# A change to a kernel

A Trainium2 kernel in raw Bass. Each change is traced through the code before it is run; then its result is given, and at the end why.

## The inputs

The reference program's inputs, by name, type and shape:

~~~text
r_x: float32 [1024, 2048]
ids: int32 [1024, 4]
tbl_0: float32 [1000000, 4]
tbl_1: float32 [10000, 4]
tbl_2: float32 [10000, 4]
tbl_3: float32 [100000, 4]
W_top1: float32 [2560, 512]
b_top1: float32 [512]
W_top2: float32 [512, 256]
b_top2: float32 [256]
W_top3: float32 [256, 1]
L0_rec_er_W1: float32 [2048, 2048]
L0_rec_er_b1: float32 [2048]
L0_rec_er_g1: float32 [2048]
L0_rec_er_be1: float32 [2048]
L0_rec_er_W2: float32 [2048, 2048]
L0_rec_er_b2: float32 [2048]
L0_rec_ei_W1: float32 [2048, 2048]
L0_rec_ei_b1: float32 [2048]
L0_rec_ei_g1: float32 [2048]
L0_rec_ei_be1: float32 [2048]
L0_rec_ei_W2: float32 [2048, 2048]
L0_rec_ei_b2: float32 [2048]
L0_rec_Wq_r: float32 [512, 512]
L0_rec_bq_r: float32 [512]
L0_rec_Wq_i: float32 [512, 512]
L0_rec_bq_i: float32 [512]
L0_rec_Wk_r: float32 [512, 512]
L0_rec_bk_r: float32 [512]
L0_rec_Wk_i: float32 [512, 512]
L0_rec_bk_i: float32 [512]
L0_rec_Wv_r: float32 [512, 512]
L0_rec_bv_r: float32 [512]
L0_rec_Wv_i: float32 [512, 512]
L0_rec_bv_i: float32 [512]
L0_rec_Wo_r: float32 [512, 512]
L0_rec_bo_r: float32 [512]
L0_rec_Wo_i: float32 [512, 512]
L0_rec_bo_i: float32 [512]
L0_rec_int_Wr: float32 [4, 512, 512]
L0_rec_int_Wi: float32 [4, 512, 512]
L0_rec_meas_Mr: float32 [512, 512]
L0_rec_meas_Mi: float32 [512, 512]
L0_rec_post_W: float32 [512, 512]
L0_rec_post_b: float32 [512]
L0_rec_post_g: float32 [512]
L0_rec_post_be: float32 [512]
~~~

## The kernel

This version passes the check below. Parts that the changes do not touch are left out, as marked.

~~~python
from contextlib import ExitStack
import concourse.bass as bass
import concourse.mybir as mybir
F32 = mybir.dt.float32
F32R = mybir.dt.float32r
BF16 = mybir.dt.bfloat16
U32 = mybir.dt.uint32
ACT = mybir.ActivationFunctionType
ALU = mybir.AluOpType
AX = mybir.AxisListType
P = 128
TOK = 1024
# ... lines 13 to 19 left out
TT = TOK // P
PARTITION = 224 * 1024 - 32
BT = 64
GB = P // N
SB = 8
KI = IN // P
KD = D // P
# ... lines 27 to 31 left out
TR = 8
COL_B2 = 4 * KI
COL_BC = 4 * KI + 2 * MT
COL_PG = COL_BC + 8 * KD
# ... lines 36 to 41 left out
def split3(mm, out, ahi, alo, bhi, blo, first, last, **more):
    mm(out, ahi, bhi, start=first, stop=False, **more)
    mm(out, ahi, blo, start=False, stop=False, **more)
    return mm(out, alo, bhi, start=False, stop=last, **more)
def zeroth(c):
    return isinstance(c, int) and c == 0
class Stage:
    def __init__(self, nc, tag):
        self.nc, self.tag, self.ctx, self.sems = nc, tag, ExitStack(), []
    def sb(self, name, shape, dt=F32):
        return self.ctx.enter_context(self.nc.sbuf_tensor(f"{self.tag}_{name}", shape, dt))
# ... lines 53 to 56 left out
    def sem(self, name):
        made = self.ctx.enter_context(self.nc.semaphore(f"{self.tag}_{name}"))
        self.sems.append(made)
        return made
# ... lines 61 to 63 left out
def phase_first_layers(nc, g):
    s = Stage(nc, "a")
    R, RW, HW = 3, 4, 256
    NM = 7
    X_OF = (((0, 0), (0, 1)), ((1, 0), (1, 1)), ((0, 0),), ((1, 1),), ((0, 1), (1, 1)), ((0, 0), (1, 1)), ((1, 0), (0, 0)))
# ... lines 69 to 92 left out
    with s.ctx:
        quads = (g.xraw, g.c11, g.c21, g.c22)
        x, wraw = g.x_all, g.w_ring
        hst = g.c21[:, :, :].rearrange("p a (b f) -> p (a b) f", b=2)
        hl = g.c11[:, :, :].rearrange("p (a b) (c f) -> p a (b c) f", a=2, c=4)
        hi = s.sb("hi", [P, R, 3 * W], F32R)
        lo = s.sb("lo", [P, R, 3 * W], F32R)
# ... lines 100 to 108 left out
        w_loaded = g.ring_in
# ... lines 110 to 207 left out
        def _(act):
# ... lines 209 to 216 left out
            def normalise(br, half, t):
                act.wait_ge(shift_done, 2 * br + half + 1)
                i = br * TT + half * TH + t
                for q in (2 * half, 2 * half + 1):
                    ins = act.activation(quads[q][:, t, :], quads[q][:, t, :], ACT.Identity, bias=shift[:, i:i + 1],
                                         scale=g.rstd[:, i:i + 1])
                ins.then_inc(normed, 1)
# ... lines 224 to 233 left out
            for st in range(STEPS):
# ... lines 235 to 241 left out
                else:
                    act.wait_ge(x_loaded[k], 32)
                    xs = x_block(k, *X_OF[m][0])
# ... lines 245 to 267 left out
            for j in range(2):
                src = g.h_scr[0, :, :, j * HW:j * HW + HW]
                act.dma_start(hl[:, j, :, :], src.rearrange("t p f -> p t f")).then_inc(g.h_loaded[j], 16)
        @block.vector
        def _(dve):
# ... lines 273 to 289 left out
            def low(st):
# ... lines 291 to 302 left out
                xs = sums[:, st % 2, 0:W] if len(X_OF[m]) == 2 else x_block(k, *X_OF[m][0])
# ... lines 304 to 325 left out
            def statistics(br, m, t):
                q = FINAL[m]
                dve.wait_ge(c_made, added(br * NM + m) + len(INTO[m]) * (t + 1))
                for c in range(2):
                    i = (quad_chunk(br, q) + c) * TT + quad_rows(q) + t
                    dve.bn_stats(g.stats[:, i:i + 1, :], quads[q][:, t, c * W:(c + 1) * W]).then_inc(stats_done, 1)
# ... lines 332 to 373 left out
        def _(pe):
            def pair(st, t):
                br, m, k = parts(st)
                p, r = br * NM + m, st % R
                if k == 0 and p > 0:
                    pe.wait_ge(c_made, added(p - 1) + len(INTO[(p - 1) % NM]) * (t + 1))
                rows = slice(t * P, (t + 1) * P)
                for c in range(2):
                    f = slice((1 + c) * W, (2 + c) * W)
                    ins = split3(pe.matmul, g.ps[:, 2 * t + c, :], hi[:, r, rows], lo[:, r, rows], hi[:, r, f], lo[:, r, f],
                                 k == 0 and FRESH[m], k == KH - 1, skip_group_check=not FRESH[m])
                if k == KH - 1:
                    ins.then_inc(bank_full, 1)
                elif t == TH - 1:
                    ins.then_inc(used, 1)
# ... lines 389 to 413 left out
def phase_second_layers(nc, g):
    s = Stage(nc, "b")
    R, RW, HW = 3, 4, 256
# ... lines 417 to 446 left out
    with s.ctx:
        quads = (g.xraw, g.c11, g.c21, g.c22)
        gr, wraw = g.x_all, g.w_ring
        hl = g.c11[:, :, :].rearrange("p (a b) (c f) -> p a (b c) f", a=2, c=4)
        hi = s.sb("hi", [P, R, 3 * W], F32R)
        lo = s.sb("lo", [P, R, 3 * W], F32R)
# ... lines 453 to 455 left out
        w_loaded, base = g.ring_in, g.ring_base
# ... lines 457 to 464 left out
        turned = s.sem("turned")
        gelu_done = s.sem("gelu_done")
        s_hi = s.sem("s_hi")
        s_split = s.sem("s_split")
# ... lines 469 to 491 left out
        def _(sp):
# ... lines 493 to 506 left out
            for st in range(ALL):
# ... lines 508 to 511 left out
                for i, (a, b) in enumerate(W_OF[m]):
# ... lines 513 to 516 left out
                    src = second_piece(g, br, k + KH * b, 4 * a + (0 if p is None else 2 * p), cs)
# ... lines 518 to 523 left out
            for e in range(2):
                for h in range(2):
                    src = g.s_scr[e, h].rearrange("c p k n b -> p c (k n b)")[:, 0:BT // GB, :]
                    sp.dma_start(sx[:, e, h, :, :, :].bitcast(F32).rearrange("p g k c -> p g (k c)"), src).then_inc(g.x_loaded[e], 16)
        @block.gpsimd
        def _(pool):
            def store(br, m):
                q = FINAL[m]
                done = br * 4 * len(FINAL) + 4 * list(FINAL).index(m)
                a, j = q // 2, q % 2
                for i in range(4):
                    for h, ready, src, sent in ((0, s_hi, shi[:, i % 2, :], st_hi[i % 2]), (1, s_split, quarter(q, i), st_lo[q])):
                        pool.wait_ge(ready, done + i + 1)
                        c = CT * j + 4 * i
                        dst = g.s_scr[br, h, c:c + 4, :, 2 * a:2 * a + 2].rearrange("c p k n b -> p c (k n b)")
                        pool.dma_start(dst, (src.bitcast(F32) if h == 0 else src).rearrange("p (c x) -> p c x", c=4)).then_inc(sent, 16)
# ... lines 540 to 546 left out
        def _(act):
# ... lines 548 to 558 left out
            def load_h(br, j):
                src = g.h_scr[br * 4 + j // 2, :, :, (j % 2) * HW:(j % 2) * HW + HW]
                act.dma_start(hl[:, j % 2, :, :], src.rearrange("t p f -> p t f")).then_inc(h_loaded[j % 2], 16)
            def gelu(br, kt):
# ... lines 563 to 567 left out
                act.activation(gr[:, place(kt), :], g.ps[:, bank:bank + 2, :].rearrange("p a n -> p (a n)"), ACT.Gelu,
                               bias=g.cols[:, (2 * br + 1) * KI + kt:(2 * br + 1) * KI + kt + 1],
                               scale=g.cols[:, 2 * br * KI + kt:2 * br * KI + kt + 1]).then_inc(gelu_done, 1)
# ... lines 571 to 742 left out
        def _(pe):
# ... lines 744 to 771 left out
            def pair(st, t):
                br, m, p, k = parts(st)
                for f in (2 * t, 2 * t + 1):
                    if k == 0:
                        if m == 1 and f >= TH:
                            pe.wait_ge(c_made, begun(br, 1) - TH + (f - TH + 1))
                        elif m == 1:
                            pe.wait_ge(gelu_done, (br + 1) * KI)
                        elif m == 2:
                            pe.wait_ge(c_made, begun(br, 1) + f + 1)
                        else:
                            pe.wait_ge(c_made, begun(br, m - 1) + len(INTO[m - 1]) * (t + 1))
                    ins = product(st % R, f, f, k == 0, k == KH - 1, FRESH[m])
                    if k == KH - 1 and m == 1:
                        ins.then_inc(bank_full, 1)
                if k == KH - 1 and m > 1:
                    ins.then_inc(bank_full, 1)
                elif k < KH - 1 and t == TH - 1:
                    ins.then_inc(used, 1)
            for st in range(ALL):
# ... lines 792 to 805 left out
                elif not (m == 2 and k == KH - 1):
                    pe.wait_ge(split, st + 1)
                    for t in range(TH):
                        pair(st, t)
def phase_states(nc, g):
    s = Stage(nc, "s")
    NB = TOK // BT
    C = N * BT
    NG = BT // GB
    GH = NG * 2
    SG = GB // SB
    SC = N * SB
    NP = 8 * KD
    M_Q, M_K, M_V, M_O = 0, 2, 4, 6
    LAST_B = NB - 1
    LAST = TT - 1
    LEAST = 1e-34
    FLOOR = 2e-38
# ... lines 824 to 829 stand in the diff
        wraw = g.wraw
        turns = ExitStack()
        def sb_t(name, shape, dt=F32):
            return turns.enter_context(nc.sbuf_tensor(f"t_{name}", shape, dt))
# ... lines 834 to 866 left out
        sqr = s.sb("sqr", [P, 2, W])
# ... lines 868 to 874 left out
        def f32(ap):
            return ap.bitcast(F32)
# ... lines 877 to 882 stand in the diff
        zhi, zlo = whi[:, 25, :], wlo[:, 25, :]
        rhi, rlo = whi[:, 26, :], wlo[:, 26, :]
        z = sqi[:, 0, :]
        yt, yj = sqi[:, 1, 0:TOP2], sqi[:, 1, TOP2:]
        def turned(t, x):
            w = 18 + 3 * (t % 2) + x
            return whi[:, w, :], wlo[:, w, :]
# ... lines 890 to 917 left out
        w_loaded, w_hi, w_split = g.w_loaded, g.w_hi, g.w_split
# ... lines 919 to 923 left out
        multiplied = s.sem("multiplied")
# ... lines 925 to 928 left out
        newton = s.sem("newton")
        unit = s.sem("unit")
        chain = s.sem("chain")
# ... lines 932 to 937 stand in the diff
        folded = s.sem("folded")
        len_done = s.sem("len_done")
        len_inv = s.sem("len_inv")
        scaled = s.sem("scaled")
        stored = s.sem("stored")
        row_in = s.sem("row_in")
# ... lines 944 to 952 stand in the diff
        a_turned = s.sem("a_turned")
        a_hi = s.sem("a_hi")
# ... lines 955 to 985 left out
        M_RESTS = 2 * KD
        def rests(n):
            return n - min(max(n - 2 * NP, 0), M_RESTS)
        def last_home(i):
            return (ohi, olo)[i // 2][:, :, :, :].rearrange("p k e c -> p (k e c)")[:, (i % 2) * 2 * W:(i % 2 + 1) * 2 * W]
        def bcol(mat, m, rows=slice(0, P)):
# ... lines 992 to 1000 left out
                body(b, False)
        def last(b):
# ... lines 1003 to 1009 stand in the diff
            return tt[:, 0, :]
        @block.sync
# ... lines 1012 to 1018 stand in the diff
            def load_s(b, e):
                for h in range(2):
                    src = g.s_scr[e, h].rearrange("c p k n b -> p c (k n b)")[:, bass.ds(b * NG, NG), :]
                    sp.dma_start(sx[:, e, h, :, :, :].bitcast(F32).rearrange("p g k c -> p g (k c)"),
                                 src).then_inc(x_loaded[e], 16)
            def store_a(b):
                for m in range(KD):
                    sp.wait_ge(t_split, b * 8 + (2 * m + 2))
                    for e in range(2):
                        for h, t in enumerate((thi, tlo)):
# ... lines 1029 to 1050 left out
            def load(t, n):
                if not zeroth(t) or n >= 2:
                    sp.wait_ge(multiplied, t * 8 + (2 * n - 2))
                for half in range(P // BT):
                    src = g.a_scr[bass.ds(t * (P // BT) + half, 1), n].rearrange("o p v k t -> p (o v k) t")
                    sp.dma_start(ax[:, n % 2, :, :, half * BT:(half + 1) * BT].bitcast(F32).rearrange(
                        "p v k t -> p (v k) t"), src).then_inc(a_loaded[n % 2], 16)
            def store(t):
                sp.wait_ge(scaled, t + 1)
                sp.dma_start(g.sup_scr[bass.ds(t, 1)].rearrange("o p a n -> p (o a n)"),
                             sup[:, :, :].rearrange("p a n -> p (a n)")).then_inc(stored, 16)
# ... lines 1062 to 1099 left out
            load(LAST, 3)
            store(LAST - 2)
            sp.wait_ge(multiplied, LAST * 8 + 6)
# ... lines 1103 to 1108 left out
            sp.wait_ge(multiplied, LAST * 8 + 8)
# ... lines 1110 to 1112 left out
                piece(i)
            store(LAST - 1)
            sup_back(3)
# ... lines 1116 to 1124 stand in the diff
            done = g.out.rearrange("(t p) o -> p (t o)", p=P)
            sp.wait_ge(y_done, LAST)
            sp.dma_start(done[:, 0:LAST], y[:, 0:LAST], allow_slow_non_contiguous=True).then_inc(out_done, 16)
            sp.wait_ge(y_done, TT)
            sp.dma_start(done[:, LAST:TT], y[:, LAST:TT], allow_slow_non_contiguous=True).then_inc(out_done, 16)
            sp.wait_ge(out_done, 32)
        @block.gpsimd
        def _(pool):
            def fold(t):
                pool.wait_ge(folded, t * 2 + 1)
                if not isinstance(t, int) or t < LAST:
                    pool.wait_ge(newton, t * 2 + 3)
                pool.wait_ge(stored, t * 16)
                pool.tensor_tensor(sup[:, :, :], cs[:, :, 2, :], cs[:, :, 3, :], ALU.add).then_inc(folded, 1)
            for i in range(4):
                for h, ready, src, sent in ((0, last_hi, f32(last_home(i)), g.st_hi[i % 2]), (1, last_split, g.c22[:, i, :], g.st_lo[3])):
# ... lines 1141 to 1143 left out
                    pool.dma_start(dst, src.rearrange("p (c x) -> p c x", c=4)).then_inc(sent, 16)
# ... lines 1145 to 1147 left out
            for t in range(TT):
                pool.wait_ge(projected, (t + 2) * 8 + 5)
                for f, tbl in enumerate((g.tbl_0, g.tbl_1, g.tbl_2, g.tbl_3)):
                    pool.indirect_dma_start(
                        out=emb[:, t, f * N:(f + 1) * N], out_offset=None, in_=tbl,
                        in_offset=bass.IndirectOffsetOnAxis(ap=ids[:, t, f:f + 1].bitcast(U32), axis=0)).then_inc(emb_in, 16)
# ... lines 1154 to 1162 stand in the diff
            def q_evac(b, m):
                if not isinstance(b, int) or 4 * b + m >= 2:
                    act.wait_ge(scored, b * 4 + (m - 1))
# ... lines 1166 to 1171 left out
            def t_square(b, m):
# ... lines 1173 to 1175 left out
                act.activation(sq[:, :, :, :].rearrange("p a g c -> p (a g c)"), b_sc[:, m % 2, 0:2 * GH * SC],
                               ACT.Square).then_inc(t_squared, 1)
# ... lines 1178 to 1210 left out
            def pieces(i0, i1):
                for i in range(i0, i1):
                    act.wait_ge(w_loaded[i % TR], 16 * (i // TR + 1))
                    act.activation(whi[:, i % NP, :], wraw[:, i % NP, :], ACT.Copy).then_inc(w_hi, 1)
# ... lines 1215 to 1248 left out
            def negate(t, n):
# ... lines 1250 to 1252 left out
                for h in range(2):
                    act.activation(ng[:, n % 2, h, :, :], f32(ax[:, n % 2, 2 + h, :, :]), ACT.Copy,
                                   scale=-1.0).then_inc(negated, 1)
# ... lines 1256 to 1286 left out
            def length(t):
                act.wait_ge(folded, t * 2 + 2)
                if isinstance(t, int) and t == LAST:
                    junk = cs[:, 0, 0:2, :]
                else:
                    junk = sqi[:, :, :]
                    act.wait_ge(mag_done, t * 4 + 8)
                    act.wait_ge(newton, t * 2 + 4)
                act.activation(junk, sup[:, :, :], ACT.Square, accum_out=nrm[:, 0:1]).then_inc(len_done, 1)
                act.wait_ge(len_done, t * 2 + 1)
                act.activation(nrm[:, 1:2], nrm[:, 0:1], ACT.Sqrt, bias=g.tiny[:, :]).then_inc(len_done, 1)
            def scale(t):
                act.wait_ge(len_inv, t + 1)
                act.activation(sup[:, :, :], sup[:, :, :], ACT.Copy, scale=nrm[:, 2:3]).then_inc(scaled, 1)
            def body(t, first):
# ... lines 1302 to 1312 left out
                if not first:
                    length(t - 1)
                begin(t, 0, 2)
                if not first:
# ... lines 1317 to 1334 stand in the diff
            def amp_high(t):
                act.wait_ge(a_turned, t + 1)
                if t >= 1:
                    act.wait_ge(posted, t)
                act.activation(ahi, g.ps[:, B_POST, :], ACT.Copy).then_inc(a_hi, 1)
# ... lines 1340 to 1342 left out
            def gelu(t):
# ... lines 1344 to 1346 left out
                else:
                    act.wait_ge(newton, 2 * TT)
                for k in range(KD):
                    act.activation(z[:, k * P:(k + 1) * P], g.ps[:, B_TOP1, k * P:(k + 1) * P], ACT.Gelu,
                                   bias=g.cols[:, COL_PBE + k:COL_PBE + k + 1],
                                   scale=g.cols[:, COL_PG + k:COL_PG + k + 1]).then_inc(z_done, 1)
# ... lines 1353 to 1355 left out
                act.activation(zhi, z, ACT.Copy).then_inc(z_hi, 1)
# ... lines 1357 to 1371 left out
            pieces(NP + 4, NP + 2 * KD)
# ... lines 1373 to 1375 left out
            pieces(NP + 2 * KD, NP + 3 * KD)
            t_high(LAST_B, 2)
            t_high(LAST_B, 3)
            pieces(NP + 3 * KD, NP + 4 * KD)
            negate(0, 1)
            pieces(NP + 4 * KD, 2 * NP)
            act.wait_ge(k_made, 2)
            negate(0, 2)
            body(0, True)
            with act.Fori(1, LAST) as t:
# ... lines 1386 to 1418 stand in the diff
                    gelu(e - 2)
                if 0 <= e - 3 < TT:
                    relu(e - 3)
# ... lines 1422 to 1433 stand in the diff
                if not isinstance(b, int) or 4 * b + m >= 2:
                    dve.wait_ge(scored, b * 4 + (m - 1))
                dve.wait_ge(projected, b * 8 + (2 * m + 2))
                for h in range(2):
                    for e, part, at_half, sign in K_PARTS:
                        ins = dve.tensor_scalar(ks[half(at_half), m % 2, h, part, :], b_k[half(h), m % 2, e * C:(e + 1) * C],
                                                bcol(M_K + e, m, half(h)), float(sign), ALU.add, ALU.mult)
                    ins.then_inc(k_read[h], 1)
            def pick(b, m):
# ... lines 1443 to 1445 left out
                dve.tensor_tensor(m2[:, :, :], sq[:, 0, :, :], sq[:, 1, :, :], ALU.add).then_inc(t_summed, 1)
                terms = m2[:, :, :].rearrange("p g (n b) -> p (g n) b", n=N)
                dve.wait_ge(t_summed, b * 4 + (m + 1))
                dve.tensor_tensor(terms, terms, same[:, :].unsqueeze(1).to_broadcast([P, GH * N, SB]), ALU.mult).then_inc(stepped, 1)
# ... lines 1450 to 1452 left out
                dve.tensor_reduce(mg2[:, m, :, :].rearrange("p g n -> p (g n)"), terms, AX.X, ALU.add).then_inc(picked, 1)
# ... lines 1454 to 1510 left out
            def pieces(i0, i1):
                for i in range(i0, i1):
                    assert not 2 * NP <= i < 2 * NP + M_RESTS
                    dve.wait_ge(w_hi, i + 1)
                    dve.tensor_tensor(wlo[:, i % NP, :], wraw[:, i % NP, :], f32(whi[:, i % NP, :]),
                                      ALU.subtract).then_inc(w_split, 1)
# ... lines 1517 to 1554 left out
            def inverse_length(b):
                dve.wait_ge(len_done, b * 2 + 2)
                dve.reciprocal(nrm[:, 2:3], nrm[:, 1:2]).then_inc(len_inv, 1)
            class Tile:
# ... lines 1559 to 1564 left out
                def add_squares(self, h):
                    dve.wait_ge(squared, self.t * 8 + (4 * h + 4))
                    dve.tensor_tensor(sqi[:, :, :], sqr[:, :, :], sqi[:, :, :], ALU.add).then_inc(summed, 1)
                def refine(self, h):
                    n = slice(2 * h, 2 * h + 2)
                    dve.wait_ge(seeded, self.t * 2 + (h + 1))
                    dve.wait_ge(mag_done, self.t * 4 + (2 * h + 1))
                    if h == 0 and not self.first:
                        dve.wait_ge(weighed, self.t)
                    self.link(dve.scalar_tensor_tensor(out=inv[:, n, :], in0=mag[:, n, :], scalar=-1.0, in1=sqr[:, :, :],
                                                       op0=ALU.mult, op1=ALU.mult))
                    dve.scalar_tensor_tensor(out=inv[:, n, :], in0=inv[:, n, :], scalar=2.0, in1=sqr[:, :, :],
                                             op0=ALU.add, op1=ALU.mult).then_inc(newton, 1)
                    dve.wait_ge(newton, self.t * 2 + (h + 1))
                def unit_vector(self, n):
                    if not self.first and n in (0, 2):
                        dve.wait_ge(folded, self.t * 2 - (1 - n // 2))
                    dve.tensor_tensor(cs[:, :, n, :], g.ps[:, 2 * n:2 * n + 2, :],
                                      inv[:, n, :].unsqueeze(1).to_broadcast([P, 2, W]), ALU.mult).then_inc(unit, 1)
                def pair(self, i, j):
                    t, p = self.t, p_of(i, j)
                    if i == 0 and j < 3:
                        dve.wait_ge(mag_done, t * 4 + 2 * j)
                    self.link(dve.tensor_tensor(zz[:, :], zero[:, i, :], zero[:, j, :], ALU.add))
                    dve.wait_ge(unit, done_units(t, j))
                    if (i, j) != (0, 1):
                        dve.wait_ge(w_begun, t * N + (j if i == 0 else 4))
                    elif not self.first:
                        dve.wait_ge(w_begun, t * N)
                    self.link(dve.tensor_tensor(tt[:, :, :], cs[:, :, i, :], cs[:, :, j, :], ALU.mult))
                    self.link(dve.tensor_tensor(p, p, tt[:, 1, :], ALU.add))
                    ins = dve.tensor_tensor(p, p, zz[:, :], ALU.add)
                    if i == 0:
                        ins.then_inc(p_made, 1)
                        dve.wait_ge(p_made, t * 3 + j)
                    else:
                        self.link(ins)
# ... lines 1602 to 1609 left out
                def units(self):
                    self.refine(0)
                    self.unit_vector(0)
                    self.unit_vector(1)
                    self.add_squares(1)
# ... lines 1615 to 1632 left out
                def pairs_23(self):
                    self.pair(2, 3)
                    self.weigh(2, 3, 3, 2)
                    self.weigh(2, 3, 2, 3)
                    self.rescale(2, 4)
                def product(self):
                    dve.wait_ge(rescaled, self.t * 3 + 3)
                    dve.tensor_tensor(cs[:, :, :, :], cs[:, :, :, :], inv[:, :, :].unsqueeze(1).to_broadcast([P, 2, N, W]),
                                      ALU.mult).then_inc(weighed, 1)
                    dve.wait_ge(weighed, self.t + 1)
                    dve.tensor_tensor(cs[:, :, 2:4, :], cs[:, :, 0:2, :], cs[:, :, 2:4, :], ALU.add).then_inc(folded, 1)
                    assert self.done == STEPS
            def body(t, first):
                tile = Tile(t, first)
                if first:
                    tile.add_squares(0)
                tile.units()
                tile.pair(0, 1)
                tile.refine(1)
                tile.unit_vector(2)
                tile.unit_vector(3)
                tile.pairs_02()
                if not first:
                    inverse_length(t - 1)
                tile.pairs_03()
                tile.pairs_12()
                tile.pairs_13()
# ... lines 1660 to 1684 stand in the diff
                dve.tensor_tensor(u, g.ps[:, B_POST, :], row[:, 0:W], ALU.add).then_inc(u_read, 1)
                dve.wait_ge(u_read, t + 1)
# ... lines 1687 to 1692 stand in the diff
                dve.tensor_scalar(u, u, umv[:, 0:1], usd[:, 1:2], ALU.subtract, ALU.mult).then_inc(u_ready, 1)
            def z_low(t):
                dve.wait_ge(z_hi, t + 1)
                dve.tensor_tensor(zlo, z, f32(zhi), ALU.subtract).then_inc(z_split, 1)
            def add_rx(t):
                dve.wait_ge(tx_in[t % 2], 16 * (t // 2 + 1))
                dve.wait_ge(top1, t + 1)
                dve.tensor_tensor(tx[t % 2], g.ps[:, B_TOP1, :], tx[t % 2], ALU.add).then_inc(t1_read, 1)
            def r_low(t):
                dve.wait_ge(r_hi, t + 1)
                dve.scalar_tensor_tensor(out=rlo, in0=g.ps[:, B_TOP2, :], scalar=0.0, in1=f32(rhi),
                                         op0=ALU.max, op1=ALU.subtract).then_inc(r_split, 1)
            def output(t):
                dve.wait_ge(top2, t + 1)
                dve.tensor_tensor(yt, g.ps[:, B_TOP2, 0:TOP2], row[:, W:W + TOP2], ALU.add).then_inc(y_step, 1)
                dve.wait_ge(y_step, t + 1)
                dve.scalar_tensor_tensor(out=yj, in0=yt, scalar=0.0, in1=row[:, W + TOP2:2 * W],
                                         op0=ALU.max, op1=ALU.mult, accum_out=y[:, t:t + 1]).then_inc(y_done, 1)
# ... lines 1711 to 1724 left out
            pieces(NP + 4, NP + 2 * KD)
            t_low(LAST_B, 0)
            t_low(LAST_B, 1)
            pieces(NP + 2 * KD, NP + 3 * KD)
            t_low(LAST_B, 2)
            t_low(LAST_B, 3)
            pieces(NP + 3 * KD, 2 * NP)
            for i in range(2):
                dve.wait_ge(a_stored[i], 64 * (2 * NB + 1))
            body(0, True)
            body(1, False)
# ... lines 1736 to 1770 stand in the diff
                    normalise(e - 1)
                if 0 <= e - 2 < TT:
# ... lines 1773 to 1782 stand in the diff
                pe.wait_ge(w_split, (M_Q, M_K)[i] * KD + 2 * KD)
                if i == 0:
                    if not isinstance(b, int) or 4 * b + m >= 1:
                        pe.wait_ge(q_read, b * 8 + 2 * m)
                elif not isinstance(b, int) or 4 * b + m >= 2:
# ... lines 1788 to 1792 left out
                for e in range(2):
                    pe.wait_ge(x_loaded[e], b * 32 + 32)
                    for k in range(KD):
                        w = ((M_Q, M_K)[i] + e) * KD + k
                        mm = split3(pe.matmul, out[:, e * C:(e + 1) * C], whi[:, w, m * P:(m + 1) * P],
                                    wlo[:, w, m * P:(m + 1) * P], sx[:, e, 0, :, k, :], sx[:, e, 1, :, k, :],
                                    k == 0, k == KD - 1)
                mm.then_inc(projected, 1)
            def values(b, i):
# ... lines 1802 to 1812 left out
                for k in range(KD):
                    w = (M_V + e) * KD + k
                    mm = split3(pe.matmul, b_val[i], sx[:, e, 0, gr, k, :], sx[:, e, 1, gr, k, :],
                                whi[:, w, :], wlo[:, w, :], k == 0, k == KD - 1)
                mm.then_inc(v_full, 1)
            def score(b, m):
# ... lines 1819 to 1826 left out
                for h in range(2):
                    for gr in range(NG):
# ... lines 1829 to 1831 left out
                        for sg in range(SG):
                            mm = pe.matmul(bank[sg * SC:(sg + 1) * SC, :, h * NG + gr], q[:, sg], k[:, sg], start=True, stop=True)
                mm.then_inc(scored, 1)
            def mix(b, m):
# ... lines 1836 to 1839 left out
                for h in range(2):
                    for gr in range(NG):
                        x = h * NG + gr
                        mm = pe.matmul(pm(b, m)[:, x * P:(x + 1) * P],
# ... lines 1844 to 1846 left out
            def out_part(b, m, e, k0, k1):
                for k in range(k0, k1):
                    w = (M_O + e) * KD + k
                    mm = split3(pe.matmul, o_bank(b, m)[:, e * C:(e + 1) * C], whi[:, w, m * P:(m + 1) * P],
# ... lines 1851 to 1853 left out
            def project_out(b, m):
# ... lines 1855 to 1863 left out
                for e in range(2):
                    mm = out_part(b, m, e, 0, KD)
# ... lines 1866 to 1905 left out
            def vectors(t, n, first):
# ... lines 1907 to 1910 left out
                for part in range(2):
                    for x in range(2):
                        if part == 0 and x == 1:
                            pe.wait_ge(negated, t * 8 + (2 * n + 2))
                        for k in range(KD):
                            w = (2 * n + (x if part == 0 else 1 - x)) * KD + k
                            if part == 0 and first:
                                pe.wait_ge(w_split, NP + w + 1)
                            a = ax[:, n % 2, :, k, :]
                            hi, lo = ((a[:, 0], a[:, 1]), (ng[:, n % 2, 0, k, :], ng[:, n % 2, 1, k, :]) if part == 0
                                      else (a[:, 2], a[:, 3]))[x]
                            mm = split3(pe.matmul, g.ps[:, 2 * n + part, :], hi, lo, whi[:, w, :], wlo[:, w, :],
                                        x == 0 and k == 0, x == 1 and k == KD - 1)
                    mm.then_inc(multiplied, 1)
            def turn_sup(t):
                pe.wait_ge(sup_in[t % 2], 16 * (t // 2 + 1))
                if t == 0:
                    pe.wait_ge(unit, done_units(LAST, 0))
                else:
                    pe.wait_ge(s_split, t * 3)
                for part in range(2):
# ... lines 1932 to 1950 stand in the diff
                    mm = pe.transpose(g.ps[:, bank, k * P:(k + 1) * P], src[:, k * P:(k + 1) * P], g.ident[:, :])
                mm.then_inc(done, 1)
            def layer(bank, hi, lo, piece, done, width=W):
                for k in range(KD):
                    c = slice(k * P, (k + 1) * P)
                    if width == W:
                        wh, wl = whi[:, piece + k, :], wlo[:, piece + k, :]
                    else:
                        half = slice((k % 2) * width, (k % 2 + 1) * width)
                        wh, wl = whi[:, piece + k // 2, half], wlo[:, piece + k // 2, half]
                    mm = split3(pe.matmul, g.ps[:, bank, 0:width], hi[:, c], lo[:, c], wh, wl, k == 0, k == KD - 1)
                mm.then_inc(done, 1)
            def turn_amp(t):
                pe.wait_ge(amp_done, t + 1)
                if t == 0:
                    pe.wait_ge(unit, done_units(LAST, 2))
                else:
                    pe.wait_ge(u_read, t)
                turn(amp, B_POST, a_turned)
            def post(t):
                pe.wait_ge(w_split, rests(2 * NP + W_T1))
                pe.wait_ge(a_split, t + 1)
                layer(B_POST, ahi, alo, W_POST, posted)
# ... lines 1974 to 1980 stand in the diff
            def top_one(t):
                pe.wait_ge(w_split, rests(2 * NP + W_T2))
                pe.wait_ge(z_split, t + 1)
                layer(B_TOP1, zhi, zlo, W_T1, top1)
            def turn_r(t):
                pe.wait_ge(t1_read, t + 1)
                if t == 0:
                    pe.wait_ge(unit, done_units(LAST, 3))
                else:
                    pe.wait_ge(y_step, t)
                turn(tx[t % 2], B_TOP2, r_turned)
            def top_two(t):
                pe.wait_ge(w_split, rests(2 * NP + N_TOP))
                pe.wait_ge(r_split, t + 1)
                layer(B_TOP2, rhi, rlo, W_T2, top2, TOP2)
            pe.sem_inc(unit, N)
# ... lines 1997 to 2000 left out
                    vectors(t, n, False)
            turn_sup(0)
# ... lines 2003 to 2008 stand in the diff
                    turn_amp(e - 1)
                if 0 <= e - 2 < TT:
                    turn_z(e - 2)
# ... lines 2012 to 2018 stand in the diff
                    top_one(e - 2)
                if 0 <= e - 3 < TT:
                    top_two(e - 3)
def build(nc, g):
    with ExitStack() as ctx:
        g.ps = ctx.enter_context(nc.psum_tensor("banks", [P, 8, W], F32))
        g.cols = ctx.enter_context(nc.sbuf_tensor("cols", [P, NCOL], F32))
        g.ident = ctx.enter_context(nc.sbuf_tensor("ident", [P, P], F32))
# ... lines 2027 to 2037 left out
        with ExitStack() as first:
            g.x_all = first.enter_context(nc.sbuf_tensor("x_all", [P, KI, TOK], F32))
# ... lines 2040 to 2042 left out
            g.w_ring = first.enter_context(nc.sbuf_tensor("w_ring", [P, 4, 2 * W], F32))
        g.hi = s.sb("hi", [P, 2 * KI, W], F32R)
        with nc.sbuf_tensor("g_wraw", [P, 2 * KI, W], F32) as g.wraw:
            pass
        g.lo = s.sb("lo", [P, 2 * KI, W], F32R)
        g.w_loaded = [s.sem(f"w_loaded{i}") for i in range(TR)]
        g.x_loaded = [s.sem(f"x_loaded{e}") for e in range(2)]
        g.w_hi = s.sem("w_hi")
# ... lines 2051 to 2058 left out
        with nc.sbuf_tensor("stats", [P, CHUNKS_A * TT, 6], F32) as g.stats, ExitStack() as ctx2:
            g.mv = ctx2.enter_context(nc.sbuf_tensor("mv", [P, 2 * TT, 2], F32))
            g.rstd = ctx2.enter_context(nc.sbuf_tensor("rstd", [P, 2 * TT], F32))
# ... lines 2062 to 2072 left out
def layout(inputs):
# ... lines 2074 to 2092 left out
    pieces = []
# ... lines 2094 to 2108 left out
def program(nc, arrays):
# ... lines 2110 to 2118 left out
    g.h_scr = nc.dram_tensor("h_scr", (CHUNKS_A, TT, P, W), F32, kind="Internal").ap()
    g.s_scr = nc.dram_tensor("s_scr", (2, 2, TOK // GB, P, KD, N, GB), F32, kind="Internal").ap()
    g.a_scr = nc.dram_tensor("a_scr", (TOK // BT, N, P, 4, KD, BT), F32, kind="Internal").ap()
# ... lines 2122 to 2132 left out
~~~

## The check

Each version is built for the chip and then run in the instruction-level simulator with its race detector on. The run must end, and the outputs must be finite and agree with the reference within bounds. A version can fail by a data race, a semaphore race, a deadlock, NaN or inf, wrong values, a read of memory that it has not written, or a refusal by the build. The simulator fills memory that was never written with NaN and refuses most reads of bytes that still belong to an earlier tile. The race detector takes semaphore waits and drains, with what follows from them, as order. Queue order serves between TensorE's matmuls and transposes, except in the row-tile case below; on another engine it does not order a compute instruction's write after an earlier compute instruction's read, whatever the distance. It also counts as data races, when nothing orders them, two engines on one PSUM bank and 32-partition quadrant, reads included; two matmuls from different row tiles of one tiling mode into one bank and quadrant; and two Pool instructions in which different Q7 cores both read or both write the same 16 partitions, the cores being counted from each operand's start partition. A wait on an engine's compute instruction covers its earlier compute instructions. Most reads of SBUF or PSUM bytes last written under another tensor's name are refused, padding included.

## Change 1, to the kernel above

~~~diff
--- before.py
+++ after.py
@@ -824,6 +824,7 @@
     WEIGHED = {(0, 1): 0, (0, 2): 1, (0, 3): 1, (1, 2): 2, (1, 3): 2, (2, 3): 2}
     STEPS = 2 + 6 + 2 * 6 + 3 + sum(WEIGHED.values())
     W_MR, W_MI, W_POST, W_T1, W_T2 = 0, KD, 2 * KD, 3 * KD, 4 * KD
+    W_MS = 27
     with s.ctx:
         ids, emb, k01 = g.ids_sb, g.emb, g.k01
         whi, wlo = g.hi, g.lo
@@ -877,6 +878,7 @@
         tx = [ef[:, b, :] for b in range(2)]
         row = ef[:, 2:4, :].rearrange("p a n -> p (a n)")
         sqm = ef[:, 4:6, :]
+        s_sum, m_sum = sqr[:, 0, :], sqr[:, 1, :]
         amp, u = ef[:, 6, :], ef[:, 7, :]
         e_sup = [ef[:, 8 + 2 * b:10 + 2 * b, :].rearrange("p a (k x) -> p a k x", k=KD) for b in range(2)]
         ahi, alo = whi[:, 24, :], wlo[:, 24, :]
@@ -932,6 +934,8 @@
         st_in = s.sem("st_in")
         p_made = s.sem("p_made")
         w_begun = s.sem("w_begun")
+        ms_made = s.sem("ms_made")
+        ms_hi = s.sem("ms_hi")
         m_split = s.sem("m_split")
         rescaled = s.sem("rescaled")
         weighed = s.sem("weighed")
@@ -944,9 +948,13 @@
         sup_in = [s.sem(f"sup_in{i}") for i in range(2)]
         tx_in = [s.sem(f"tx_in{i}") for i in range(2)]
         s_turned = s.sem("s_turned")
+        s_copied = s.sem("s_copied")
+        m_copied = s.sem("m_copied")
+        s_summed = s.sem("s_summed")
         s_hi = s.sem("s_hi")
         s_split = s.sem("s_split")
         measured = s.sem("measured")
+        m_step = s.sem("m_step")
         m_squared = s.sem("m_squared")
         m_summed = s.sem("m_summed")
         amp_done = s.sem("amp_done")
@@ -1003,7 +1011,7 @@
             return isinstance(b, int) and b == LAST_B
         def pm(b, m):
             return (b_pm, b_q, b_k[:, 0, :], b_k[:, 1, :])[m] if last(b) else b_pm
-        B_SUP, B_M, B_POST, B_TOP1, B_TOP2 = 0, 2, 4, 5, 6
+        B_SUP, B_M, B_POST, B_TOP1, B_TOP2 = 0, 2, 5, 6, 7
         def done_units(t, n):
             return t * N + (N + n + 1)
         def p_of(i, j):
@@ -1012,7 +1020,7 @@
         def _(sp):
             def piece(i):
                 if 2 * NP <= i - TR < 2 * NP + M_RESTS:
-                    sp.wait_ge(m_split, i - TR - 2 * NP + 1)
+                    sp.wait_ge(w_hi, i - TR + 1)
                 elif i >= TR:
                     sp.wait_ge(w_split, rests(i - TR + 1))
                 sp.dma_start(wraw[:, i % NP, :], g.w_pieces[i]).then_inc(w_loaded[i % TR], 16)
@@ -1116,9 +1124,9 @@
             sup_back(4)
             sup_back(5)
             top_x(2)
-            store(LAST)
             sup_back(6)
             top_x(3)
+            store(LAST)
             sup_back(7)
             for t in range(4, TT):
                 top_x(t)
@@ -1154,9 +1162,6 @@
             fold(0)
             with pool.Fori(1, LAST) as t:
                 fold(t)
-            for i in range(2 * NP, 2 * NP + M_RESTS):
-                pool.wait_ge(w_hi, i + 1)
-                pool.tensor_tensor(wlo[:, i % NP, :], wraw[:, i % NP, :], f32(whi[:, i % NP, :]), ALU.subtract).then_inc(m_split, 1)
             fold(LAST)
         @block.scalar
         def _(act):
@@ -1317,18 +1322,36 @@
                     scale(t - 1)
                 begin(t, 0, 3)
                 negate(t + 1, 2)
-            def sup_high(t):
-                for x, sign in ((0, 1), (1, 1), (1, -1)):
-                    act.wait_ge(s_turned, t * 2 + x + 1)
+            def sup_copy(t):
+                act.wait_ge(s_turned, t * 2 + 2)
+                if t >= 1:
+                    act.wait_ge(s_split, t * 3)
+                else:
+                    act.wait_ge(newton, 2 * TT)
+                act.activation(s_sum, g.ps[:, B_SUP + 1, :], ACT.Copy).then_inc(s_copied, 1)
+            def m_copy(t):
+                act.wait_ge(measured, t * 3 + 1)
+                if t >= 1:
+                    act.wait_ge(m_step, t * 3)
+                else:
+                    act.wait_ge(newton, 2 * TT)
+                act.activation(m_sum, g.ps[:, B_M, :], ACT.Copy).then_inc(m_copied, 1)
+            def sup_high(t, xs=range(3)):
+                for x in xs:
+                    if x < 2:
+                        act.wait_ge(s_turned, t * 2 + x + 1)
+                    else:
+                        act.wait_ge(s_summed, t + 1)
                     if t >= 2:
-                        act.wait_ge(measured, 2 * (t - 1))
-                    hi = turned(t, x if sign > 0 else 2)[0]
-                    act.activation(hi, g.ps[:, B_SUP + x, :], ACT.Copy, scale=float(sign)).then_inc(s_hi, 1)
-            def square_m(t, part):
-                act.wait_ge(measured, 2 * t + part + 1)
-                if t >= 1:
-                    act.wait_ge(m_summed, t)
-                act.activation(sqm[:, part, :], g.ps[:, B_M + part, :], ACT.Square).then_inc(m_squared, 1)
+                        act.wait_ge(measured, 3 * (t - 1))
+                    src = g.ps[:, B_SUP + x, :] if x < 2 else s_sum
+                    act.activation(turned(t, x)[0], src, ACT.Copy).then_inc(s_hi, 1)
+            def sum_high():
+                act.wait_ge(ms_made, 1)
+                act.activation(whi[:, W_MS:W_MS + KD, :], wraw[:, W_MS:W_MS + KD, :], ACT.Copy).then_inc(ms_hi, 1)
+            def square_m(t):
+                act.wait_ge(m_step, 3 * t + 3)
+                act.activation(sqm, sqm, ACT.Square).then_inc(m_squared, 1)
             def amplitude(t):
                 act.wait_ge(m_summed, t + 1)
                 act.activation(amp, amp, ACT.Sqrt).then_inc(amp_done, 1)
@@ -1386,33 +1409,38 @@
                 body(t, False)
             t = LAST
             squares(t, 0)
+            pieces(2 * NP, 2 * NP + 2 * KD)
             negate(t, 3)
             squares(t, 1)
             lengths(t, 0)
-            pieces(2 * NP, 2 * NP + KD)
             squares(t, 2)
-            pieces(2 * NP + KD, 2 * NP + 2 * KD)
+            sum_high()
             squares(t, 3)
-            sup_high(0)
+            sup_high(0, (0, 1))
             lengths(t, 1)
             strengths(t)
+            sup_copy(0)
+            m_copy(0)
+            sup_high(0, (2,))
+            sup_high(1, (0,))
+            sup_copy(1)
+            sup_high(1, (1,))
             begin(t, 0, 1)
+            sup_high(1, (2,))
             length(t - 1)
-            square_m(0, 0)
+            square_m(0)
+            amplitude(0)
+            pieces(2 * NP + 2 * KD, 2 * NP + 3 * KD)
             begin(t, 0, 2)
             scale(t - 1)
-            sup_high(1)
             begin(t, 0, 3)
-            pieces(2 * NP + 2 * KD, 2 * NP + 3 * KD)
-            square_m(0, 1)
-            amplitude(0)
             for e in range(1, TT + 3):
-                if e == 4:
-                    length(LAST)
                 if e < TT:
-                    square_m(e, 0)
+                    m_copy(e)
                 if e + 1 < TT:
-                    sup_high(e + 1)
+                    sup_high(e + 1, (0,))
+                    sup_copy(e + 1)
+                    sup_high(e + 1, (1, 2))
                 if e - 1 < TT:
                     amp_high(e - 1)
                 if 0 <= e - 2 < TT:
@@ -1422,12 +1450,15 @@
                 if e == 1:
                     pieces(2 * NP + 3 * KD, 2 * NP + N_TOP)
                 if e == 4:
-                    scale(LAST)
+                    length(LAST)
                 if e < TT:
-                    square_m(e, 1)
-                    amplitude(e)
+                    square_m(e)
                 if e - 1 < TT:
                     deviation(e - 1)
+                if e < TT:
+                    amplitude(e)
+                if e == 4:
+                    scale(LAST)
         @block.vector
         def _(dve):
             def k_evac(b, m):
@@ -1660,25 +1691,46 @@
                 tile.pairs_23()
                 Tile(t + 1, False).add_squares(0)
                 tile.product()
-            def sup_low(t):
-                for x, sign in ((0, 1), (1, 1), (1, -1)):
-                    hi, lo = turned(t, x if sign > 0 else 2)
-                    dve.wait_ge(s_hi, t * 3 + (1 if x == 0 else 3))
-                    if sign > 0:
-                        ins = dve.tensor_tensor(lo, g.ps[:, B_SUP + x, :], f32(hi), ALU.subtract)
-                    else:
-                        ins = dve.scalar_tensor_tensor(out=lo, in0=g.ps[:, B_SUP + x, :], scalar=-1.0, in1=f32(hi),
-                                                       op0=ALU.mult, op1=ALU.subtract)
-                    ins.then_inc(s_split, 1)
+            def weights_summed():
+                for i in range(2 * NP, 2 * NP + 2 * KD):
+                    dve.wait_ge(w_loaded[i % TR], 16 * (i // TR + 1))
+                dve.wait_ge(multiplied, LAST * 8 + 8)
+                dve.tensor_tensor(wraw[:, W_MS:W_MS + KD, :], wraw[:, W_MR:W_MR + KD, :], wraw[:, W_MI:W_MI + KD, :],
+                                  ALU.add).then_inc(ms_made, 1)
+            def m_rests(w):
+                if w == W_MS:
+                    dve.wait_ge(ms_hi, 1)
+                else:
+                    dve.wait_ge(w_hi, 2 * NP + w + KD)
+                    dve.wait_ge(ms_made, 1)
+                dve.tensor_tensor(wlo[:, w:w + KD, :], wraw[:, w:w + KD, :], f32(whi[:, w:w + KD, :]),
+                                  ALU.subtract).then_inc(m_split, 1)
+            def sup_sum(t):
+                dve.wait_ge(s_hi, t * 3 + 1)
+                dve.wait_ge(s_copied, t + 1)
+                dve.tensor_tensor(s_sum, g.ps[:, B_SUP, :], s_sum, ALU.add).then_inc(s_summed, 1)
+            def sup_low(t, xs=range(3)):
+                for x in xs:
+                    hi, lo = turned(t, x)
+                    dve.wait_ge(s_hi, t * 3 + x + 1)
+                    dve.tensor_tensor(lo, g.ps[:, B_SUP + x, :] if x < 2 else s_sum, f32(hi), ALU.subtract).then_inc(s_split, 1)
+            def m_parts(t):
+                dve.wait_ge(m_copied, t + 1)
+                dve.wait_ge(measured, t * 3 + 2)
+                dve.tensor_tensor(sqm[:, 0, :], m_sum, g.ps[:, B_M + 1, :], ALU.subtract).then_inc(m_step, 1)
+                dve.tensor_tensor(m_sum, m_sum, g.ps[:, B_M + 1, :], ALU.add).then_inc(m_step, 1)
+                dve.wait_ge(m_step, t * 3 + 2)
+                dve.wait_ge(measured, t * 3 + 3)
+                dve.tensor_tensor(sqm[:, 1, :], g.ps[:, B_M + 2, :], m_sum, ALU.subtract).then_inc(m_step, 1)
             def sum_m(t):
-                dve.wait_ge(m_squared, t * 2 + 2)
+                dve.wait_ge(m_squared, t + 1)
                 if t >= 1:
                     dve.wait_ge(a_turned, t)
                 dve.tensor_tensor(amp, sqm[:, 0, :], sqm[:, 1, :], ALU.add).then_inc(m_summed, 1)
             def amp_low(t):
                 dve.wait_ge(a_hi, t + 1)
                 dve.tensor_tensor(alo, g.ps[:, B_POST, :], f32(ahi), ALU.subtract).then_inc(a_split, 1)
-            def normalise(t):
+            def statistics(t):
                 dve.wait_ge(posted, t + 1)
                 if t >= 1:
                     dve.wait_ge(z_turned, t)
@@ -1687,6 +1739,7 @@
                 dve.bn_stats(ust[:, :], u).then_inc(u_step, 1)
                 dve.wait_ge(u_step, t * 3 + 1)
                 dve.bn_aggr(umv[:, :], ust[:, :]).then_inc(u_step, 1)
+            def normalise(t):
                 dve.wait_ge(sd_done, t + 1)
                 dve.reciprocal(usd[:, 1:2], usd[:, 0:1]).then_inc(u_step, 1)
                 dve.wait_ge(u_step, t * 3 + 3)
@@ -1736,35 +1789,50 @@
             with dve.Fori(2, LAST) as t:
                 body(t, False)
             tile = Tile(LAST, False)
-            tile.units()
-            sup_low(0)
-            tile.pair(0, 1)
+            tile.refine(0)
+            tile.unit_vector(0)
+            tile.unit_vector(1)
+            weights_summed()
+            m_rests(W_MR)
+            tile.add_squares(1)
+            sup_low(0, (0, 1))
+            m_rests(W_MI)
             tile.refine(1)
             tile.unit_vector(2)
+            sup_sum(0)
+            m_rests(W_MS)
+            sup_low(0, (2,))
             tile.unit_vector(3)
+            tile.pair(0, 1)
+            sup_low(1, (0,))
+            sup_sum(1)
+            sup_low(1, (1,))
+            m_parts(0)
+            sup_low(1, (2,))
             tile.pairs_02()
             inverse_length(LAST - 1)
-            sup_low(1)
+            sum_m(0)
             tile.pairs_03()
             pieces(2 * NP + 2 * KD, 2 * NP + 3 * KD)
-            sum_m(0)
             dve.wait_ge(row_in, 16)
             for e in range(1, TT + 3):
-                if e == 4:
-                    inverse_length(LAST)
                 if e + 1 < TT:
-                    sup_low(e + 1)
+                    sup_low(e + 1, (0,))
+                    sup_sum(e + 1)
+                    sup_low(e + 1, (1, 2))
                 if e - 1 < TT:
                     amp_low(e - 1)
                 if 0 <= e - 2 < TT:
                     z_low(e - 2)
                 if 0 <= e - 3 < TT:
                     r_low(e - 3)
+                if e < TT:
+                    m_parts(e)
                 if e == 1:
                     pieces(2 * NP + 3 * KD, 2 * NP + N_TOP)
                     tile.pairs_12()
-                if e == 2:
-                    tile.pairs_23()
+                if e - 1 < TT:
+                    statistics(e - 1)
                 if e < TT:
                     sum_m(e)
                 if e - 1 < TT:
@@ -1773,10 +1841,13 @@
                     add_rx(e - 2)
                 if 0 <= e - 3 < TT:
                     output(e - 3)
-                if e == 1:
+                if e == 2:
                     tile.pairs_13()
-                if e == 2:
+                if e == 3:
+                    tile.pairs_23()
                     tile.product()
+                if e == 4:
+                    inverse_length(LAST)
         @block.tensor
         def _(pe):
             def project(b, m, i):
@@ -1932,19 +2003,21 @@
                     for k in range(KD):
                         mm = pe.transpose(g.ps[:, B_SUP + part, k * P:(k + 1) * P], e_sup[t % 2][:, part, k, :], g.ident[:, :])
                     mm.then_inc(s_turned, 1)
-            def measure(t, part):
-                pe.wait_ge(m_split, M_RESTS)
-                pe.wait_ge(s_split, t * 3 + 3)
+            def measure(t, x):
+                pe.wait_ge(m_split, x + 1)
+                pe.wait_ge(s_split, t * 3 + x + 1)
                 if t == 0:
-                    pe.wait_ge(unit, done_units(LAST, 1))
+                    pe.wait_ge(unit, done_units(LAST, 1 + x // 2))
+                elif x == 0:
+                    pe.wait_ge(m_copied, t)
                 else:
-                    pe.wait_ge(m_squared, 2 * t - 1 + part)
-                for i, (x, w) in enumerate(((0, W_MR), (2, W_MI)) if part == 0 else ((0, W_MI), (1, W_MR))):
-                    hi, lo = turned(t, x)
-                    for k in range(KD):
-                        c = slice(k * P, (k + 1) * P)
-                        mm = split3(pe.matmul, g.ps[:, B_M + part, :], hi[:, c], lo[:, c], whi[:, w + k, :], wlo[:, w + k, :],
-                                    i == 0 and k == 0, i == 1 and k == KD - 1)
+                    pe.wait_ge(m_step, 3 * t - 2 + x)
+                hi, lo = turned(t, x)
+                w = (W_MR, W_MI, W_MS)[x]
+                for k in range(KD):
+                    c = slice(k * P, (k + 1) * P)
+                    mm = split3(pe.matmul, g.ps[:, B_M + x, :], hi[:, c], lo[:, c], whi[:, w + k, :], wlo[:, w + k, :],
+                                k == 0, k == KD - 1)
                 mm.then_inc(measured, 1)
             def turn(src, bank, done):
                 for k in range(KD):
@@ -1974,7 +2047,7 @@
             def turn_z(t):
                 pe.wait_ge(u_ready, t + 1)
                 if t == 0:
-                    pe.wait_ge(unit, done_units(LAST, 2))
+                    pe.wait_ge(unit, done_units(LAST, 3))
                 else:
                     pe.wait_ge(t1_read, t)
                 turn(u, B_TOP1, z_turned)
@@ -2003,6 +2076,7 @@
             for e in range(TT + 3):
                 if e < TT:
                     measure(e, 0)
+                    measure(e, 1)
                 if e + 1 < TT:
                     turn_sup(e + 1)
                 if 0 <= e - 1 < TT:
@@ -2012,7 +2086,7 @@
                 if 0 <= e - 3 < TT:
                     turn_r(e - 3)
                 if e < TT:
-                    measure(e, 1)
+                    measure(e, 2)
                 if 0 <= e - 1 < TT:
                     post(e - 1)
                 if 0 <= e - 2 < TT:
~~~

### Trace

1. The hunks in order.
   - `W_MS = 27` names a weight slot.
   - `s_sum, m_sum` are views of `sqr[:, 0]` and `sqr[:, 1]`.
   - New semaphores: `ms_made, ms_hi, s_copied, m_copied, s_summed, m_step`.
   - Banks become SUP 0-1, M 2-4, POST 5, TOP1 6, TOP2 7.
   - SP `piece` waits `w_hi` instead of `m_split`; `store(LAST)` moves later.
   - Pool loses the low-part loop.
   - ACT gains `sup_copy, m_copy, sum_high`; `sup_high` and `square_m` change, and its tail is reordered.
   - DVE gains `weights_summed, m_rests, sup_sum, m_parts`; `normalise` is split; `units()` is unrolled and the pairs move.
   - PE `measure` has three products, one per bank; `turn_z` waits for unit 3.

2. Banks. `unit_vector(n)` reads banks 2n and 2n+1. Measure x=0,1 (banks 2,3) waits `done_units(LAST, 1)` and x=2 (bank 4) waits unit 2. POST in 5 waits unit 2; TOP1 in 6 and TOP2 in 7 wait unit 3. All are covered, and bank 7 is the eighth and last.

3. Arithmetic. Products are r·MR, i·MI and (r+i)(MR+MI). `m_parts` forms P0−P1 and P2−(P0+P1), the real and imaginary parts of the complex product, matching the old pairing (0,MR),(2,MI) and (0,MI),(1,MR) with slot 2 as −i. Values are right.

4. Weight slots. Could `W_MS` collide? With `NP = 8 * KD` and slots 24, 25, 26 used for a, z and r, `W_MS` takes KD slots from 27. At KD=4 that is 27-30 of 32, last used by `vectors(LAST, 3)`. `weights_summed` waits `multiplied, LAST * 8 + 8` before writing `wraw` there. `sum_high` waits `ms_made`, and `m_rests(W_MS)` waits `ms_hi`. The buffers `g_wraw` and `g.lo` look stacked at the same bytes, because the first is released before the second is made. The low part then replaces the raw part in place, and `m_rests(W_MR)` waits `ms_made`, so the sum has read the raw slots first. Closed.

5. Is `w_loaded` still safe? Piece 72 waits `w_hi` ≥ 65, which follows ACT's own wait on piece 64, so DVE's wait of 144 is met by piece 64 alone. `ms_hi` is separate, so `w_hi` counts stay i+1. Closed.

6. Reuse of `sqr`. `sup_copy(0)` and `m_copy(0)` wait `newton` ≥ 2·8 = 16. The increment for LAST, h=1 is 7·2+2 = 16, issued by `refine(1)`, the last printed reader of `sqr`. Closed.

7. Banks 0 and 1 between ACT and DVE, reads included.
   - At t=0, DVE `sup_low(0, (0, 1))` reads bank 1 before `refine(1)`, and `sup_copy(0)` reads it after `newton` 16, which covers the earlier DVE instruction.
   - At t=1, ACT runs `sup_high(1,(0,))`, `sup_copy(1)`, `sup_high(1,(1,))`. DVE touches bank 0 after `s_hi` 4 and bank 1 after `s_hi` 5, which covers `sup_copy(1)`.
   - A middle trip, t=4, has the same order with `s_hi` 13 and 14.
   - `turn_sup(t)` waits `s_split` 3t. `s_sum` is rewritten by `sup_copy(t)` after `s_split` 3t, and that low part itself waited for ACT's read by `s_hi` 3t.

8. Banks 2-4. Only `m_copy` reads bank 2, and PE rewrites it after `m_copied, t`. Bank 3 is rewritten after `m_step` 3t−1, the second step of t−1, and bank 4 after 3t. ACT never touches banks 3 or 4 here. Closed.

9. Now the instructions inside `m_parts(t)`, which share `m_sum`:
   - first, `dve.tensor_tensor(sqm[:, 0, :], m_sum, g.ps[:, B_M + 1, :], ALU.subtract).then_inc(m_step, 1)` reads `m_sum`;
   - second, `dve.tensor_tensor(m_sum, m_sum, g.ps[:, B_M + 1, :], ALU.add).then_inc(m_step, 1)` writes `m_sum`;
   - then `dve.wait_ge(m_step, t * 3 + 2)`.

   Does anything order the second's write after the first's read? Both are on VectorE, both need only `m_copied` t+1 and `measured` 3t+2, and both waits stand before the first. At t=0 the wait for `m_step` 2 comes after both are issued. No drain stands between them either. The check states that queue order outside TensorE does not order a write after an earlier read. The Trainium skill's VectorE page likewise says the pipeline flush is a start-to-start gap and not a data-visibility fence. The later wait closes the third instruction's read of `m_sum`, but not this pair.

10. Could a wait elsewhere order the pair? None stands between two adjacent instructions. The surrounding code takes care at comparable places: `product` waits `weighed` before writing `cs[:, :, 2:4, :]`, and `m_rests` waits `ms_made` before overwriting what the sum read. This pair repeats for every t from 0 to 7. It is an unordered read and write of `sqr[:, 1, :]`.

11. Does a hang come first?
   - `refine(1)` waits `lengths(t, 1)` on ACT, behind `sum_high` (`ms_made`, given earlier on DVE) and `sup_high(0,(0,1))`, which needs unit 0.
   - `m_copy(0)` needs measure (0,0): `m_split` 1, `s_split` 1, unit 1. All are given before DVE blocks on `s_hi` 3.
   - `turn_sup(1)` needs `s_split` 3 and follows measure (0,1).
   - `sup_low(1, (2,))` needs `s_hi` 6, behind `begin(t, 0, 1)`, which follows `pair(0, 1)`. Measure (0,2) needs `s_split` 3 and `m_split` 3, both before `m_parts(0)`.

   So `m_parts(0)` is reached, as far as the printed lines show.

12. The tail. `store(LAST)` waits for `scale(LAST)` at the end of e=4, after `product` at e=3 and `fold(LAST)`. `sup_back(7)` is needed by `turn_sup(7)` at PE e=6, and `top_x(3)` waits on work of e=4 or earlier by its use. No cycle appears, though the bodies of `top_x` and `sup_back` are left out.

13. Weighing: banks, slots, counts and algebra hold. The one fault is the write of `m_sum` directly behind a read of it on the same engine, met on every schedule at the first `m_parts(0)`, before any later concern. The forecast is a report of a data race on that row of `sqr`.

Verdict before the run: it fails with a data race (chance of passing: 6 in 100).

### Result

The version passed the check. It also gave the right result on a Trainium2 chip.

## Why change 1 passed

A near version failed with a data race:

~~~text
PsumBankConflict: PSUM bank conflict (core 0): DVE READ(banks) and the earlier Activation READ(banks) both use PSUM bank 0, partitions 0-31, and nothing orders them: the earlier instruction is Activation instruction #1675 and engine DVE is only synchronized with Activation instructions through #1674.
Prior Instruction I-13512 : ACT Activation wait:S[s_s_turned]>=3 out=[dt.float32r@g_hi_set+10752:[[16384, 128], [1, 512]]] in=[dt.float32@banks_set:[[4096, 128], [1, 512]], 0, 1, 0] func=ActivationFunctionType.Copy  update:S[s_s_hi]++1
[cut]
~~~

From that version to this one:

~~~diff
--- before.py
+++ after.py
@@ -1423,6 +1423,7 @@
             m_copy(0)
             sup_high(0, (2,))
+            sup_high(1, (0,))
             sup_copy(1)
-            sup_high(1, (0, 1))
+            sup_high(1, (1,))
             begin(t, 0, 1)
             sup_high(1, (2,))
@@ -1438,6 +1439,7 @@
                     m_copy(e)
                 if e + 1 < TT:
+                    sup_high(e + 1, (0,))
                     sup_copy(e + 1)
-                    sup_high(e + 1)
+                    sup_high(e + 1, (1, 2))
                 if e - 1 < TT:
                     amp_high(e - 1)
@@ -1705,4 +1707,5 @@
                                   ALU.subtract).then_inc(m_split, 1)
             def sup_sum(t):
+                dve.wait_ge(s_hi, t * 3 + 1)
                 dve.wait_ge(s_copied, t + 1)
                 dve.tensor_tensor(s_sum, g.ps[:, B_SUP, :], s_sum, ALU.add).then_inc(s_summed, 1)
@@ -1802,6 +1805,7 @@
             tile.unit_vector(3)
             tile.pair(0, 1)
+            sup_low(1, (0,))
             sup_sum(1)
-            sup_low(1, (0, 1))
+            sup_low(1, (1,))
             m_parts(0)
             sup_low(1, (2,))
@@ -1814,6 +1818,7 @@
             for e in range(1, TT + 3):
                 if e + 1 < TT:
+                    sup_low(e + 1, (0,))
                     sup_sum(e + 1)
-                    sup_low(e + 1)
+                    sup_low(e + 1, (1, 2))
                 if e - 1 < TT:
                     amp_low(e - 1)
~~~

The near version broke at PSUM bank 0, which both engines read at each t. ACT reads it in `sup_high(t, (0,))`, DVE in `sup_sum(t)` and `sup_low(t, (0,))`. The Trainium skill's PSUM page and the message agree that two engines' reads of one bank and quadrant need an order.

In the near version `sup_copy(1)` came before `sup_high(1, (0, 1))`, and `sup_sum` waited only for `s_copied`. The message fits: #1675 waits `s_turned>=3` (1·2+0+1) and writes offset 10752 = 21·512, the high slot of `turned(1, 0)`. #1674 is then `sup_copy(1)`, the ACT instruction before it, and the unnamed DVE read is `sup_sum(1)`, the bank 0 reader that waited only for `s_copied`.

Here `sup_high(1, (0,))` runs first, and `dve.wait_ge(s_hi, t * 3 + 1)`, 4 at t=1, orders DVE after it. `sup_low(1, (0,))` waits for the same count. Meanwhile ACT's next reads are in bank 1, which DVE enters only at `s_hi` 5.

The adjacent read and overwrite of `m_sum` in `m_parts` was not reported, and the chip result was right. The second instruction walks the same elements, in the same order, behind the first. No printed wait separates the two, and why the checker accepts them is not shown.

The trace in hindsight. Step 9 made the verdict. It took `dve.tensor_tensor(m_sum, m_sum, g.ps[:, B_M + 1, :], ALU.add)`, right behind a read of `m_sum`, as a certain report. It supported this with the VectorE page's warning, which concerns a read after a write: stale data, not an overwrite that overtakes an earlier read. That page shows no harm for two in-order streams over the same elements. The check's sentence on write after read does point to a race, so the printed code alone did not refute the step; but step 13's forecast of a report, "met on every schedule", was false, and the checker did not treat the pair as a race, as step 10 had it.

Step 7 closed the real risk correctly, with `s_hi` 4 and 5 at t=1 and 13 and 14 at t=4.

No step visited `sqm`, which `m_parts(e)` overwrites after `sum_m(e-1)` read it. It is ordered: `amp_low(e - 1)` stands between and waits `a_hi`, which follows `a_turned`, `amp_done` and `m_summed`.

To carry over. When a new reader on a second engine joins a PSUM bank, check that the semaphore it waits on follows every read the first engine makes of that bank, except those that themselves wait for the new reader, not just the copy whose result it consumes. A warning about stale reads is not evidence about an overwrite behind a read of the same elements; the check's own sentence covers that case, and one unexplained pass does not lift it.
